# A change to a kernel

A Trainium2 kernel in raw Bass. Each change is traced through the code before it is run; then its result is given, and at the end why.

## The inputs

From the reference program:

~~~python
kernel_name = 'mk_hybrid_d1_jaxref_r8_99d317'
~~~

The reference program's inputs, by name, type and shape:

~~~text
L0_attn_a_x: float32 [16, 512, 128]
L0_attn_a_qkv_w: float32 [128, 384]
L0_attn_a_qkv_b: float32 [384]
L0_attn_a_out_w: float32 [128, 128]
L0_attn_a_out_b: float32 [128]
L0_attn_b_W_in: float32 [512, 128]
L0_attn_b_W_x: float32 [40, 256]
L0_attn_b_W_dt: float32 [256, 8]
L0_attn_b_b_dt: float32 [256]
L0_attn_b_A_log: float32 [256, 16]
L0_attn_b_W_bc: float32 [32, 256]
L0_attn_b_W_zy: float32 [256, 256]
L0_attn_b_W_mix: float32 [256, 256]
L0_attn_b_D: float32 [256]
L0_attn_b_ln_gamma: float32 [256]
L0_attn_b_ln_beta: float32 [256]
L0_attn_b_W_out: float32 [128, 256]
L0_ffn_router_w: float32 [8, 128]
L0_ffn_gate_w: float32 [8, 128, 256]
L0_ffn_gate_b: float32 [8, 256]
L0_ffn_up_w: float32 [8, 128, 256]
L0_ffn_up_b: float32 [8, 256]
L0_ffn_down_w: float32 [8, 256, 128]
L0_ffn_down_b: float32 [8, 128]
~~~

## The kernel

This version passes the check below. Parts that the changes do not touch are left out, as marked.

~~~python
from contextlib import ExitStack
import numpy as np
import concourse.bass as bass
from concourse import mybir
P = 128
F32 = mybir.dt.float32
BF16 = mybir.dt.bfloat16
U32 = mybir.dt.uint32
ALU = mybir.AluOpType
ACT = mybir.ActivationFunctionType
AX = mybir.AxisListType.X
B, T, DM = 16, 512, 128
TB = T // P
NH, HD = 16, 8
HG = 4
SCALE = HD ** -0.5
# ... lines 17 to 24 left out
DI, NS, DR = 256, 16, 8
DB = DI // P
# ... lines 27 to 50 stand in the diff
class Signal:
    def __init__(self, sem, before, turn, behind, unit=1):
        self.sem, self.n, self.unit = sem, (before, turn, behind), unit
        self.seen = [0, 0, 0]
        self.total = before + ITERS * turn + behind
    def up(self, at):
        self.seen[at.section] += 1
        return self.unit
    def count(self, at, k):
        before, turn, _ = self.n
        skipped = (0, before, before + ITERS * turn)[at.section]
        value = at.seq * (self.total * self.unit) + (skipped + k) * self.unit
        return value + at.turn * (turn * self.unit) if at.section == 1 else value
    def last(self, at):
        return self.count(at, self.seen[at.section])
def hybrid_kernel(nc, t, out):
    with ExitStack() as ctx:
        sems = []
        def sb(name, shape, dt=F32):
            return ctx.enter_context(nc.sbuf_tensor(name, shape, dt))
        def signal(name, before=0, turn=0, behind=0, unit=1):
            s = Signal(ctx.enter_context(nc.semaphore(name)), before, turn, behind, unit)
            sems.append((name, s))
            return s
        ps = ctx.enter_context(nc.psum_tensor("ps", [P, 8, 512], F32))
# ... lines 76 to 88 left out
        ident = w["ident"]
# ... lines 90 to 92 left out
        held = sb("held", [P, 32])
        gamma_s = sb("gamma_s", [P, DB])
# ... lines 95 to 103 stand in the diff
        stats = sb("stats", [P, TB, 6])
        meanvar = sb("meanvar", [P, TB, 2])
# ... lines 106 to 108 left out
        da = sb("da", [P, 2, NG, TH])
        region = da[:].rearrange("p f g t -> p (f g t)")
        used = [0]
        def piece(n):
            at, used[0] = used[0], used[0] + n
            assert used[0] <= NG * T
            return region[:, at:at + n]
        work = sb("work", [P, (NHID + PROD) * T])
# ... lines 117 to 124 stand in the diff
            return work[:, at * T:(at + n) * T].rearrange("p (k t) -> p k t", t=T)
        slots = piece(2 * TB * NH * QR // 2).bitcast(BF16).rearrange(
# ... lines 127 to 150 left out
        hid = ring(2, 4).rearrange("p (e f) t -> p e f t", f=FB)
        acc = work[:, 6 * T:7 * T].rearrange("p (b c) -> p b c", b=TB)
# ... lines 153 to 172 stand in the diff
        vn = yscT[:].rearrange("p h t -> p (h t)").rearrange("p (b d) -> p b d", b=HB)
        ytmp = sb("ytmp", [P, DB, TH])
# ... lines 175 to 179 left out
        prepared_v = ctx.enter_context(nc.semaphore("prepared_v"))
        x_loaded = signal("x_loaded", 1, unit=16)
        x_free = signal("x_free", 1)
# ... lines 183 to 189 stand in the diff
                self.std = signal(name + "_std", *n)
                self.xn = signal(name + "_xn", *(TB * k for k in n))
# ... lines 192 to 241 left out
        x_mixed_a = signal("x_mixed_a", 1)
        dl_abs = signal("dl_abs", 1)
        dl_relu = signal("dl_relu", 1)
        dl_exp = signal("dl_exp", 1)
        dl_ln = signal("dl_ln", 1)
# ... lines 247 to 253 stand in the diff
        bc_done = signal("bc_done", *front)
        ss_done = signal("ss_done", *front)
        nrm_done = signal("nrm_done", *front)
# ... lines 257 to 271 stand in the diff
        zvar = signal("zvar", *back)
        zstd = signal("zstd", *back)
        znmr = signal("znmr", *back)
        v_done = signal("v_done", *back)
        vt_done = signal("vt_done", *back)
        ytmp_done = signal("ytmp_done", 0, 2, 0)
# ... lines 278 to 282 left out
        bank = lambda n: ps[:, n, :]
# ... lines 284 to 287 left out
        half5 = ps[:, 5, :].rearrange("p (b c) -> p b c", b=HB)
        half6 = ps[:, 6, :].rearrange("p (b c) -> p b c", b=HB)
        n_loads = len(WEIGHTS) + 2
        block = ctx.enter_context(nc.Block())
        def begin_with(start, steps):
            seen = [list(s.seen) for _, s in sems]
            for step in range(steps):
                start(Place(0, 0), step)
            for (_, s), before in zip(sems, seen):
                s.seen[:] = before
        @block.sync
        def _(eng):
# ... lines 300 to 305 left out
            eng.dma_start(w_dt[DR:DR + 1, :], t["b_dt"]).then_inc(loaded, 16)
# ... lines 307 to 317 stand in the diff
            eng.dma_start(out_t[B - 1], x_out).then_inc(stored.sem, 16)
            eng.wait_ge(stored.sem, 16 * (B + 1))
# ... lines 320 to 323 left out
        def _(eng):
# ... lines 325 to 475 left out
            def ssm_inputs(at):
# ... lines 477 to 509 left out
                for cb in range(NCB):
                    if cb >= 4:
                        eng.wait_ge(da_ready.sem, da_ready.count(at, cb - 3))
# ... lines 513 to 521 left out
                eng.wait_ge(da_ready.sem, da_ready.count(at, NCB))
            def tokens(hf, tb, shift=1):
                at = (hf * HB + tb) * P + shift
                return slice(at, at + P)
            def front_x(at, hf, kf):
                if at.section or kf:
                    eng.wait_ge(c_copied.sem, c_copied.count(at, kf))
# ... lines 529 to 534 left out
            def front_y(at, hf, kf):
                eng.wait_ge(y_ready.sem, y_ready.count(at, kf + 1 if at.section else 1))
# ... lines 537 to 542 left out
                for tb in range(HB):
                    for h in range(DB):
                        mm = eng.matmul(half6[:, tb, :], yT[:, h, tokens(hf, tb)], mix_y[:, h, :],
                                        start=False, stop=(tb == HB - 1 and h == DB - 1))
# ... lines 547 to 571 stand in the diff
                    for h in range(DB):
                        mm = eng.matmul(half5[:, tb, h * P:(h + 1) * P],
                                        yscT[:, h, tb * P:(tb + 1) * P], ident[:], start=False,
                                        stop=(tb == HB - 1 and h == DB - 1))
                mm.then_inc(z_done.sem, z_done.up(at))
            def back_v(at, hf, kb):
                eng.wait_ge(v_done.sem, v_done.count(at, kb + 1))
                for h in range(DB):
                    for tb in range(HB):
                        mm = eng.transpose(ps[:, 5, h * TH + tb * P:h * TH + (tb + 1) * P],
                                           vn[:, tb, h * P:(h + 1) * P], ident[:])
# ... lines 583 to 636 stand in the diff
                            eng.wait_ge(y_ready.sem, y_ready.count(at, 1))
                            for e in range(DB):
                                gate_y(0, e)
                        back_d(at, hf)
# ... lines 641 to 647 stand in the diff
                    mm = eng.matmul(ps[:, 6 + e, hf * TH:(hf + 1) * TH],
                                    w["w_zy"][:, h, e * P:(e + 1) * P],
                                    yT[:, h, hf * TH:(hf + 1) * TH],
# ... lines 651 to 656 left out
            def ssm_output(at):
                eng.wait_ge(y_ready.sem, y_ready.count(at, 2))
# ... lines 659 to 671 left out
            with eng.Fori(0, B) as b:
                at = Place(b, 0)
# ... lines 674 to 686 stand in the diff
                mixture(at, Place(b + 1, 0))
        @block.scalar
        def _(eng):
# ... lines 690 to 693 left out
            def copy_turned(at, n, dst, src):
                eng.wait_ge(n.turned.sem, n.turned.count(at, 1))
                eng.activation(dst, src, ACT.Copy).then_inc(n.xnT.sem, n.xnT.up(at))
            def start(at, step):
# ... lines 698 to 701 left out
                if step >= 2:
# ... lines 703 to 705 left out
                    eng.activation(qk_slots[:, 0, :, s + 1:s + 3, :],
                                   qk_slots[:, 0, :, s:s + 1, :].broadcast_to([P, TB * NH, 2, HD]),
                                   ACT.Copy).then_inc(repeated_a.sem, repeated_a.up(at))
            def attention(at):
# ... lines 710 to 717 left out
                def copy_max(h):
                    eng.wait_ge(max_turned.sem, max_turned.count(at, h + 1))
                    eng.activation(heads[BIAS:BIAS + 2, h % QUAD, 0], ps[BIAS:BIAS + 2, 6, :],
                                   ACT.Copy).then_inc(max_copied.sem, max_copied.up(at))
                def exp(h, kb):
# ... lines 723 to 725 left out
                    eng.activation(probsT[:, h % HG, kb, :], bank(3 + (TB * h + kb) % 2), ACT.Exp,
                                   scale=SCALE).then_inc(exped.sem, exped.up(at))
# ... lines 728 to 745 left out
            def mixture(at, coming=None):
# ... lines 747 to 750 left out
                def silu(u):
# ... lines 752 to 755 left out
                    eng.activation(gs[:, u % 2, :], bank(u % 2), ACT.Silu,
                                                 bias=w["gate_b"][:, e, f:f + 1]
# ... lines 758 to 770 left out
            def ssm_inputs(at):
# ... lines 772 to 784 left out
                eng.activation(sp[1], sp[1], ACT.Exp, scale=-1.0).then_inc(dl_exp.sem, dl_exp.up(at))
                eng.wait_ge(dl_exp.sem, dl_exp.count(at, 1))
                eng.activation(sp[3], sp[1], ACT.Ln, bias=one[:]).then_inc(dl_ln.sem, dl_ln.up(at))
                eng.wait_ge(xmix_done.sem, xmix_done.count(at, 1))
                eng.activation(x_bc[:].rearrange("p b c -> p (b c)"), ps[:, 7, 0:P], ACT.Copy)
                eng.activation(x_mixed[:].rearrange("p b c -> p (b c)"),
                               ps[:, 0:2, :].rearrange("p k c -> p (k c)"), ACT.Copy
                               ).then_inc(x_mixed_a.sem, x_mixed_a.up(at))
# ... lines 793 to 804 stand in the diff
            def front_root(at, hf, kf):
                eng.wait_ge(ss_done.sem, ss_done.count(at, kf + 1))
                eng.activation(nrm[:], ss[:], ACT.Sqrt).then_inc(nrm_done.sem, nrm_done.up(at))
            def front_c(at, hf, kf):
                eng.wait_ge(c_rep.sem, c_rep.count(at, kf + 1))
# ... lines 810 to 851 stand in the diff
                    eng.activation(gz[:, e, :], bank(6 + e), ACT.Silu
                                   ).then_inc(z2_silu.sem, z2_silu.up(at))
            eng.wait_ge(loaded, 16 * n_loads)
            eng.activation(decay[:], w["a_log"][:], ACT.Exp).then_inc(prep_a, 1)
            eng.wait_ge(prepared, 1)
            begin_with(start, 2 + PARTS)
            with eng.Fori(0, B) as b:
                at = Place(b, 0)
# ... lines 860 to 874 stand in the diff
        def _(eng):
# ... lines 876 to 879 left out
            def moments(at, src, done, nb=TB, vchain=vchain):
                for tb in range(nb):
                    ins = eng.bn_stats(stats[:, tb, :], src[:, tb, :])
                ins.then_inc(vchain.sem, vchain.up(at))
                eng.wait_ge(vchain.sem, vchain.last(at))
                hold(eng)
                for tb in range(nb):
                    ins = eng.bn_aggr(meanvar[:, tb, :], stats[:, tb, :])
                ins.then_inc(done.sem, done.up(at))
# ... lines 889 to 891 left out
            def scale(at, n, src, chain):
                eng.wait_ge(n.std.sem, n.std.count(at, 1))
                eng.reciprocal(rstd[:], std[:]).then_inc(chain.sem, chain.up(at))
                eng.wait_ge(chain.sem, chain.last(at))
# ... lines 896 to 899 left out
            def start(at, step):
# ... lines 901 to 921 left out
                if step == 5:
# ... lines 923 to 930 left out
                    for half, (first, second, op) in enumerate(((even, odd, ALU.subtract), (odd, even, ALU.add))):
# ... lines 932 to 935 left out
                        ins = eng.tensor_tensor(r[:, half], ta, tc, op)
# ... lines 937 to 957 left out
                if step == 8:
                    for part, (low, high) in enumerate(K_SLOTS):
                        if part == PARTS - 1:
                            eng.wait_ge(part_done.sem, part_done.count(at, PARTS))
                        ins = eng.tensor_copy(
# ... lines 963 to 1013 left out
            def mixture(at, dst, ready, coming=None):
# ... lines 1015 to 1031 left out
                for tb in range(TB):
                    ins = eng.max(top[:, tb, :], rt[:, 2, tb, :])
# ... lines 1034 to 1036 left out
                for tb in range(TB):
                    ins = eng.max_index(topi[:, tb, :], top[:, tb, :], rt[:, 2, tb, :])
# ... lines 1039 to 1073 left out
                def add_expert(e):
                    eng.wait_ge(downed.sem, downed.count(at, e + 1))
                    to = dst if e == NE - 1 else acc
                    for tb in range(TB):
                        ins = eng.scalar_tensor_tensor(
# ... lines 1079 to 1104 left out
            def ssm_inputs(at):
                norm(at, n_ssm, x_res)
                eng.memset(yT[:], 0.0).then_inc(y_ready.sem, y_ready.up(at))
# ... lines 1108 to 1112 left out
                flat = delta[:].rearrange("p b c -> p (b c)")
                eng.tensor_scalar(flat, sp[1], -0.5, 1.0, ALU.mult, ALU.add
                                  ).then_inc(vchain.sem, vchain.up(at))
                eng.wait_ge(vchain.sem, vchain.last(at))
# ... lines 1117 to 1119 left out
                eng.wait_ge(vchain.sem, vchain.last(at))
                eng.tensor_tensor(sp[2], sp[2], flat, ALU.mult).then_inc(vchain.sem, vchain.up(at))
                eng.wait_ge(vchain.sem, vchain.last(at))
                eng.tensor_tensor(sp[2], sp[0], sp[2], ALU.subtract).then_inc(vchain.sem, vchain.up(at))
                eng.wait_ge(vchain.sem, vchain.last(at))
                eng.wait_ge(dl_ln.sem, dl_ln.count(at, 1))
                eng.tensor_tensor(flat, sp[2], sp[3], ALU.add).then_inc(dl_ready.sem, dl_ready.up(at))
                eng.wait_ge(dl_ready.sem, dl_ready.count(at, 1))
                front_bc(at, 0, 0)
# ... lines 1129 to 1161 stand in the diff
            def front_norm(at, hf, kf):
                eng.wait_ge(nrm_done.sem, nrm_done.count(at, kf + 1))
                eng.tensor_scalar(rn[:], nrm[:], EPS, None, ALU.max).then_inc(vchain.sem, vchain.up(at))
                eng.wait_ge(vchain.sem, vchain.last(at))
# ... lines 1166 to 1178 stand in the diff
            def back_norm(at, hf, kb):
                eng.wait_ge(zstd.sem, zstd.count(at, kb + 1))
                eng.reciprocal(rstd[:, 0:HB], std[:, 0:HB]).then_inc(vchain.sem, vchain.up(at))
                eng.wait_ge(vchain.sem, vchain.last(at))
                eng.scalar_tensor_tensor(
                    out=nmr[:, 0:HB], in0=meanvar[:, 0:HB, 0], scalar=-1.0, in1=rstd[:, 0:HB],
                    op0=ALU.mult, op1=ALU.mult).then_inc(znmr.sem, znmr.up(at))
            def back_y(at, hf, kb):
                eng.wait_ge(vt_done.sem, vt_done.count(at, kb + 1))
                eng.wait_ge(ytmp_done.sem, ytmp_done.count(at, kb + 1))
                for h in range(DB):
                    ins = eng.scalar_tensor_tensor(
                        out=yT[:, h, hf * TH + 1:(hf + 1) * TH + 1], in0=ps[:, 5, h * TH:(h + 1) * TH],
                        scalar=gamma_s[:, h:h + 1], in1=ytmp[:, h, :], op0=ALU.mult, op1=ALU.add)
                ins.then_inc(y_ready.sem, y_ready.up(at))
            def scan_unit(at, hf, ks, kb, kf):
                other = 1 - hf
                follows = kb is not None
                for p in range(NP):
# ... lines 1198 to 1207 stand in the diff
                        if p == DVE_NORM:
                            back_norm(at, other, kb)
# ... lines 1210 to 1220 stand in the diff
                    eng.wait_ge(z2_silu.sem, z2_silu.count(at, e + 1))
                    eng.tensor_tensor(gy[:, e, :], gz[:, e, :], yT[:, e, 1:T + 1], ALU.mult
# ... lines 1223 to 1231 left out
            eng.tensor_scalar(gamma_s[:], w["gamma"][:], STEP, None, ALU.mult)
            eng.tensor_scalar(beta_s[:], w["beta"][:], STEP, None, ALU.mult)
# ... lines 1234 to 1236 left out
            ins = eng.tensor_scalar(mix_y[:], w["w_mix"][:], -1.0, None, ALU.mult)
            ins.then_inc(prepared_v, 1)
            eng.wait_ge(prepared_v, 1)
# ... lines 1240 to 1249 stand in the diff
            with eng.Fori(0, B) as b:
                at = Place(b, 0)
# ... lines 1252 to 1258 left out
                with eng.Fori(0, ITERS) as i:
                    turn = Place(b, 1, i)
# ... lines 1261 to 1269 left out
        def _(eng):
            def scan_unit(at, hf, ks, ready, follows):
                if not follows:
                    eng.wait_ge(stored.sem, stored.count(at, 1))
# ... lines 1274 to 1293 stand in the diff
                scan_unit(at, 0, 0, 1, False)
                with eng.Fori(0, ITERS) as i:
                    turn = Place(b, 1, i)
# ... lines 1297 to 1303 left out
def kernel(**inputs):
# ... lines 1305 to 1313 left out
    sel = np.tile(np.eye(GC, dtype=np.float32), (NK, 1))
    arrays = {
        "x": a["L0_attn_a_x"],
        "ident": np.eye(P, dtype=np.float32), "sel": sel,
        "cosine": _rows(cosine), "sine": _rows(sine),
        "experts": wide(np.arange(NE, dtype=np.float32)),
# ... lines 1320 to 1326 stand in the diff
        "router": f("router_w").T,
# ... lines 1328 to 1343 left out
~~~

## The check

Each version is built for the chip and then run in the instruction-level simulator with its race detector on. The run must end, and the outputs must be finite and agree with the reference within bounds. A version can fail by a data race, a semaphore race, a deadlock, NaN or inf, wrong values, a read of memory that it has not written, or a refusal by the build. The simulator fills memory that was never written with NaN and refuses most reads of bytes that still belong to an earlier tile.

## Change 1, to the kernel above

~~~diff
--- before.py
+++ after.py
@@ -27,24 +27,26 @@
 GC = 32
 NK = P // GC
 NCB = DI // GC
-NMP = NS // (2 * NK)
-NP = NMP * NCB
-NG = 2 * NP
+NM = NS // NK
+NG = NM * NCB
+NP = NG // 2
+QP = NP // NM
 PROD = 8
 ITERS, STEP, EPS = 8, 0.99, 1e-5
 TH = T // 2
 HB = TH // P
 RING = (0, 1, 2, 4)
 NHID = 4
-PE_X, PE_Z, PE_V, PE_Y, PE_C, PE_D = 3, 5, 8, 10, 13, 14
+PE_X, PE_Z, PE_V, PE_Y, PE_C, PE_D = 7, 5, 8, 10, 14, 12
 DVE_VAR, DVE_NORM, DVE_Y, DVE_BC, DVE_BCN, DVE_DU = 3, 4, 6, 7, 8, 8
 FIRST_C = 4
 AHEAD = 2
 MAX_AT = 3
 PE_START, ACT_START = (1, 2, 3), (4, 7)
 DVE_START = ((1,), (2,), (3,), (4, 5), (6,), (7,), (8,), (9,))
-BATCH = NP // 4
-LAG = 2
+BATCH = 2
+NB = NP // BATCH
+LAG = 3
 class Place:
     def __init__(self, seq, section, turn=0):
         self.seq, self.section, self.turn = seq, section, turn
@@ -95,9 +97,7 @@
         beta_s = sb("beta_s", [P, DB])
         decay = sb("decay", [P, NG])
         mix_y = sb("mix_y", [P, DB, DI])
-        first_da = sb("first_da", [P, NG])
-        carry = sb("carry", [P, NG])
-        mix_yd = sb("mix_yd", [P, DB, DI])
+        hend = sb("hend", [P, NG])
         x_in = sb("x_in", [P, TB, DM])
         x_res = sb("x_res", [P, TB, DM])
         xnT = sb("xnT", [P, T])
@@ -117,8 +117,8 @@
         gate_w = sb("gate_w", [P, NE, DF])
         up_w = sb("up_w", [P, NE, DF])
         down_w = sb("down_w", [P, NE, FB, DM])
-        diag = sb("diag", [P, 2, HB, NS, P])
-        third = diag[:].rearrange("p f b n t -> p (f b n t)")
+        scan_in = sb("scan_in", [P, NM, HB, NCB, NK, GC])
+        third = scan_in[:].rearrange("p m b e k c -> p (m b e k c)")
         scr = third[:, 2048:6144]
         x_out = work[:, 8 * T:9 * T].rearrange("p (b c) -> p b c", b=TB)
         def ring(at, n):
@@ -153,20 +153,19 @@
         xT = ring(0, DB)
         yT = sb("yT", [P, DB, T + 1])
         x_mixed = sb("x_mixed", [P, TB, DI])
-        x_skip = sb("x_skip", [P, TB, DI])
+        skip_u = sb("skip_u", [P, 2, HB, DI])
         x_bc = sb("x_bc", [P, TB, 2 * NS])
         dtlow = sb("dtlow", [DR + 1, T])
         cT = dtlow[0:NE]
         delta = sb("delta", [P, TB, DI])
         sp = [scr[:, 1024 * k:1024 * (k + 1)] for k in range(4)]
-        bcs = sb("bcs", [P, HB, 2, NS])
         bcq = sb("bcq", [P, HB, 2, NS])
-        bcn = sb("bcn", [P, HB, 2, NS])
+        bcn = sb("bcn", [P, 2, HB, 2, NS])
         ss = sb("ss", [P, HB * 2])
         nrm = sb("nrm", [P, HB * 2])
         rn = sb("rn", [P, HB * 2])
         du = sb("du", [P, 2, HB, DI])
-        crep = sb("crep", [P, 2, NMP, T])
+        crep = sb("crep", [P, 2, NM, TH])
         hst = work[:, 0:NHID * T].rearrange("p (k t) -> p k t", t=T)
         prod = work[:, NHID * T:].rearrange("p (k t) -> p k t", t=T)
         yscT = sb("yscT", [P, DB, TH])
@@ -183,7 +182,7 @@
         experts_loaded = ctx.enter_context(nc.semaphore("experts_loaded"))
         out_ready = signal("out_ready", behind=1)
         stored = signal("stored", behind=1, unit=16)
-        vchain = signal("vchain", 51, 12, 20)
+        vchain = signal("vchain", 48, 10, 20)
         class Norm:
             def __init__(self, name, *n):
                 self.var = signal(name + "_var", *n)
@@ -247,7 +246,6 @@
         dl_ready = signal("dl_ready", 1)
         dl_rep = signal("dl_rep", NCB)
         da_ready = signal("da_ready", NCB)
-        da_saved = signal("da_saved", 1)
         da_cut = signal("da_cut", 1)
         y_ready = signal("y_ready", 1, 2, 2)
         front = (2, 2, 0)
@@ -257,15 +255,16 @@
         bc_normed = signal("bc_normed", *front)
         u_done = signal("u_done", *front)
         du_done = signal("du_done", *front)
+        skip_done = signal("skip_done", *front)
         c_rep = signal("c_rep", *front)
         c_copied = signal("c_copied", *front)
-        filled = signal("filled", *(NMP * n for n in front))
+        filled = signal("filled", NM + 1, 2 * NM, NM - 1)
         scan = (1, 2, 1)
         b_done = signal("b_done", *(NP * n for n in scan))
         scanned = signal("scanned", *(NP * n for n in scan))
-        carried = signal("carried", NP, NP)
+        ended = [signal(f"ended{k}", NP // NHID, NP // NHID, unit=16) for k in range(NHID)]
         prod_done = signal("prod_done", *(NP * n for n in scan))
-        nsummed = signal("nsummed", 4 - LAG, 2 * 4, 4 + LAG)
+        nsummed = signal("nsummed", NB - LAG, 2 * NB, NB + LAG)
         back = (0, 2, 2)
         ysc_copied = signal("ysc_copied", *back)
         z_done = signal("z_done", *back)
@@ -307,11 +306,28 @@
             eng.dma_start(down_b[:], t["down_b"]).then_inc(stored.sem, 16)
             for dst, name in ((gate_w, "gate_w"), (up_w, "up_w"), (down_w, "down_w")):
                 eng.dma_start(dst[:], t[name]).then_inc(experts_loaded, 16)
+            def keep_ends(at, ks):
+                for p in range(NP):
+                    eng.wait_ge(scanned.sem, scanned.count(at, NP * ks + p + 1))
+                    eng.dma_start(
+                        hend[:, 2 * p:2 * p + 2],
+                        hst[:, p % NHID, :].rearrange("p (s t) -> p s t", s=2)[:, :, TH - 1]
+                            ).then_inc(ended[p % NHID].sem, ended[p % NHID].up(at))
+            def loop_ends(b):
+                keep_ends(Place(b, 0), 0)
+                with eng.Fori(0, ITERS) as i:
+                    keep_ends(Place(b, 1, i), 1)
             with eng.Fori(0, B - 1) as b:
+                loop_ends(b)
                 eng.wait_ge(x_free.sem, b + 1)
                 eng.dma_start(x_in[:], x_t[b + 1]).then_inc(x_loaded.sem, 16)
                 eng.wait_ge(out_ready.sem, b + 1)
                 eng.dma_start(out_t[b], x_out).then_inc(stored.sem, 16)
+            begun = [list(e.seen) for e in ended]
+            for e in ended:
+                e.seen[:] = (0, 0, 0)
+            loop_ends(B - 1)
+            assert begun == [list(e.seen) for e in ended]
             eng.wait_ge(x_free.sem, B)
             eng.dma_start(x_in[:], x_t[B - 1]).then_inc(x_loaded.sem, 16)
             eng.wait_ge(out_ready.sem, B)
@@ -547,25 +563,21 @@
                 mm.then_inc(u_done.sem, u_done.up(at))
             def front_c(at, hf, kf):
                 eng.wait_ge(bc_normed.sem, bc_normed.count(at, kf + 1))
-                eng.wait_ge(du_done.sem, du_done.count(at, kf + 1))
-                for mp in range(NMP):
-                    for m in range(2):
-                        for tb in range(HB):
-                            c = m * TH + tb * P
-                            for k in range(NK):
-                                n = 2 * NK * mp + 2 * k + m
-                                mm = eng.matmul(
-                                    ps[GC * k:GC * (k + 1), 6 + mp, c:c + P],
-                                    bcn[:, tb, 1, n:n + 1].broadcast_to([P, GC]), ident[:],
-                                    start=(m == 0 and tb == 0), stop=(m == 1 and tb == HB - 1))
+                eng.wait_ge(skip_done.sem, skip_done.count(at, kf + 1))
+                for m in range(NM):
+                    for tb in range(HB):
+                        c = m % 2 * TH + tb * P
+                        for k in range(NK):
+                            n = NK * m + k
+                            mm = eng.matmul(
+                                ps[GC * k:GC * (k + 1), 6 + m // 2, c:c + P],
+                                bcn[:, hf, tb, 1, n:n + 1].broadcast_to([P, GC]), ident[:],
+                                start=(m % 2 == 0 and tb == 0), stop=(m % 2 == 1 and tb == HB - 1))
                 mm.then_inc(c_rep.sem, c_rep.up(at))
             def back_d(at, hf):
                 for tb in range(HB):
-                    eng.matmul(half5[:, tb, :], ident[:], x_skip[:, hf * HB + tb, :],
+                    eng.matmul(half5[:, tb, :], ident[:], skip_u[:, hf, tb, :],
                                start=(tb == 0), stop=False)
-                    for h in range(DB):
-                        eng.matmul(half5[:, tb, :], yT[:, h, tokens(hf, tb)], mix_yd[:, h, :],
-                                   start=False, stop=False)
             def back_z(at, hf, kb):
                 eng.wait_ge(ysc_copied.sem, ysc_copied.count(at, kb + 1))
                 for tb in range(HB):
@@ -583,54 +595,45 @@
                 mm.then_inc(vt_done.sem, vt_done.up(at))
             def sum_states(at, ks, j):
                 eng.wait_ge(prod_done.sem, prod_done.count(at, NP * ks + BATCH * (j + 1)))
-                for m in range(2):
-                    for q in range(BATCH):
-                        p = BATCH * j + q
-                        mp, h = p // NCB, p % NCB // 4
-                        mm = eng.matmul(ps[GC * q:GC * (q + 1), 3, h * TH:(h + 1) * TH],
-                                        w["sel"][:], prod[:, p % PROD, m * TH:(m + 1) * TH],
-                                        start=(p < 4 and m == 0), stop=(mp == NMP - 1 and m == 1 and h == 1))
+                for q in range(4):
+                    p = BATCH * j + q // 2
+                    mm = eng.matmul(ps[GC * q:GC * (q + 1), 3, j % 2 * TH:(j % 2 + 1) * TH],
+                                    w["sel"][:], prod[:, p % PROD, q % 2 * TH:(q % 2 + 1) * TH],
+                                    start=(j == 0), stop=(j == NB - 1))
                 mm.then_inc(nsummed.sem, nsummed.up(at))
-            def scan_input(at, hf, ks, p):
-                mp, cb = divmod(p, NCB)
-                out = ps[:, RING[p % 4], :].rearrange("p (m t) -> p m t", m=2)
-                for tb in range(HB):
-                    for k in range(NK):
-                        n = 2 * NK * mp + 2 * k
-                        mm = eng.matmul(out[GC * k:GC * (k + 1), :, tb * P:(tb + 1) * P],
-                                        du[:, hf, tb, GC * cb:GC * (cb + 1)], diag[:, hf, tb, n:n + 2, :],
-                                        start=(tb == 0), stop=(hf == 0 and tb == HB - 1))
-                if hf == 1:
-                    eng.wait_ge(carried.sem, carried.count(at, NP * (ks - 1) + p + 1))
-                    mm = eng.matmul(out[:, :, 0], ident[:], carry[:, 2 * p:2 * p + 2],
-                                    start=False, stop=True)
+            def scan_input(at, p):
+                m, j = divmod(p, QP)
+                for s in range(2):
+                    for tb in range(HB):
+                        c = s * TH + tb * P
+                        mm = eng.transpose(ps[:, RING[p % 4], c:c + P],
+                                           scan_in[:, m, tb, 2 * j + s].rearrange("p k c -> p (k c)"),
+                                           ident[:])
                 mm.then_inc(b_done.sem, b_done.up(at))
-            def scan_unit(at, hf, ks, fills, kb, kf):
+            def scan_unit(at, hf, ks, kb, kf):
                 other = 1 - hf
                 follows = kb is not None
                 for p in range(NP):
-                    if p % NCB == 0:
-                        eng.wait_ge(filled.sem, filled.count(at, NMP * fills + p // NCB + 1))
-                    if p == 0:
-                        eng.wait_ge(du_done.sem, du_done.count(at, fills + 1))
+                    if p % QP == 0:
+                        eng.wait_ge(filled.sem, filled.count(at, NM * ks + p // QP + (0 if follows else 1)))
                     if p >= 4 or follows:
                         eng.wait_ge(scanned.sem, scanned.count(at, NP * ks + p - 3))
-                    scan_input(at, hf, ks, p)
-                    if follows and p % 4 == 0 and p // 4 < LAG:
-                        sum_states(at, ks - 1, 4 - LAG + p // 4)
-                    if p == 8 and follows:
+                    scan_input(at, p)
+                    if follows and p % 2 == 0 and p // 2 < LAG:
+                        sum_states(at, ks - 1, NB - LAG + p // 2)
+                    if p == 2 * LAG and follows:
                         eng.wait_ge(ysc_copied.sem, ysc_copied.count(at, ks + 1))
-                    if p >= 8 and p % 4 == 0:
-                        sum_states(at, ks, (p - 8) // 4)
+                    if p >= 2 * LAG and p % 2 == 0:
+                        sum_states(at, ks, (p - 2 * LAG) // 2)
                     if p == PE_X and kf is not None:
                         front_x(at, other, kf)
                     if p == PE_Z and follows:
                         back_z(at, other, kb)
                     if p == PE_V and follows:
                         back_v(at, other, kb)
-                    if p == (PE_Y if follows else 4) and kf is not None:
+                    if p == (PE_Y if follows else 8) and kf is not None:
                         front_y(at, other, kf)
-                    if p == (PE_C if follows else 11) and kf is not None:
+                    if p == PE_C and kf is not None:
                         front_c(at, other, kf)
                     if p == PE_D:
                         if kf is None:
@@ -641,7 +644,7 @@
                     if kf is None and p == PE_D - 2:
                         gate_x()
                 if kf is None:
-                    for j in range(4 - LAG, 4):
+                    for j in range(NB - LAG, NB):
                         sum_states(at, ks, j)
             def gate_y(hf, e):
                 for h in range(DB):
@@ -674,13 +677,13 @@
                 attention(at)
                 mixture(at)
                 ssm_inputs(at)
-                scan_unit(at, 0, 0, 0, None, 1)
+                scan_unit(at, 0, 0, None, 1)
                 with eng.Fori(0, ITERS) as i:
                     turn = Place(b, 1, i)
-                    scan_unit(turn, 1, 0, -1, 0, 0)
-                    scan_unit(turn, 0, 1, 0, 1, 1)
+                    scan_unit(turn, 1, 0, 0, 0)
+                    scan_unit(turn, 0, 1, 1, 1)
                 at = Place(b, 2)
-                scan_unit(at, 1, 0, -1, 0, None)
+                scan_unit(at, 1, 0, 0, None)
                 back_z(at, 1, 1)
                 back_v(at, 1, 1)
                 ssm_output(at)
@@ -793,12 +796,11 @@
                 front_root(at, 0, 0)
                 for cb in range(NCB):
                     eng.wait_ge(dl_rep.sem, dl_rep.count(at, cb + 1))
-                    for mp in range(NMP):
-                        for m in range(2):
-                            g = 2 * (NCB * mp + cb) + m
-                            ins = eng.activation(da[:, :, g, :], bank(RING[cb % 4]).rearrange(
-                                "p (f t) -> p f t", f=2), ACT.Exp,
-                                                 scale=decay[:, g:g + 1])
+                    for m in range(NM):
+                        g = NCB * m + cb
+                        ins = eng.activation(da[:, :, g, :], bank(RING[cb % 4]).rearrange(
+                            "p (f t) -> p f t", f=2), ACT.Exp,
+                                             scale=decay[:, g:g + 1])
                     ins.then_inc(da_ready.sem, da_ready.up(at))
                     if cb == FIRST_C + 1:
                         front_c(at, 0, 0)
@@ -810,42 +812,68 @@
                 eng.activation(crep[:, hf].rearrange("p m t -> p (m t)"),
                                ps[:, 6:8, :].rearrange("p k c -> p (k c)"), ACT.Copy
                                ).then_inc(c_copied.sem, c_copied.up(at))
-            def fill(at, hf, mp):
-                for n in range(2 * NK * mp, 2 * NK * (mp + 1)):
-                    for tb in range(HB):
-                        ins = eng.activation(diag[:, hf, tb, n, :], ident[:], ACT.Copy,
-                                             scale=bcn[:, tb, 0, n:n + 1])
-                ins.then_inc(filled.sem, filled.up(at))
-            def front(at, hf, kf):
-                front_root(at, hf, kf)
+            def fill(at, hf, m, tb):
+                for k in range(NK):
+                    n = NK * m + k
+                    ins = eng.activation(
+                        scan_in[:, m, tb, :, k, :], du[:, hf, tb, :].rearrange("p (e c) -> p e c", c=GC),
+                        ACT.Copy, scale=bcn[:, hf, tb, 0, n:n + 1])
+                return ins
+            def front_fill(at, hf, ks, kf):
+                eng.wait_ge(du_done.sem, du_done.count(at, kf + 1))
                 eng.wait_ge(bc_normed.sem, bc_normed.count(at, kf + 1))
-                fill(at, hf, 0)
+                eng.wait_ge(b_done.sem, b_done.count(at, NP * ks + QP))
+                fill(at, hf, 0, 0)
+                fill(at, hf, 0, 1).then_inc(filled.sem, filled.up(at))
                 front_c(at, hf, kf)
-                fill(at, hf, 1)
-            def back(at, hf, kb, last):
-                cols = slice(hf * TH + 1, (hf + 1) * TH + 1)
-                eng.wait_ge(nsummed.sem, nsummed.count(at, LAG + 4 * kb))
+            def back_sum(at, hf, kb):
+                eng.wait_ge(nsummed.sem, nsummed.count(at, LAG + NB * kb))
                 eng.activation(yscT[:].rearrange("p h t -> p (h t)"), bank(3),
                                                  ACT.Copy).then_inc(ysc_copied.sem, ysc_copied.up(at))
-                if not last:
-                    for h in range(DB):
-                        ins = eng.activation(ytmp[:, h, :], yT[:, h, cols], ACT.Identity,
-                                             bias=beta_s[:, h:h + 1], scale=1.0 - STEP)
-                    ins.then_inc(ytmp_done.sem, ytmp_done.up(at))
+            def back_keep(at, hf, kb):
+                for h in range(DB):
+                    ins = eng.activation(ytmp[:, h, :], yT[:, h, hf * TH + 1:(hf + 1) * TH + 1],
+                                         ACT.Identity, bias=beta_s[:, h:h + 1], scale=1.0 - STEP)
+                ins.then_inc(ytmp_done.sem, ytmp_done.up(at))
+            def back_root(at, hf, kb):
                 eng.wait_ge(zvar.sem, zvar.count(at, kb + 1))
                 eng.activation(std[:, 0:HB], meanvar[:, 0:HB, 1], ACT.Sqrt, bias=eps[:]
                     ).then_inc(zstd.sem, zstd.up(at))
+            def back_v(at, hf, kb):
                 eng.wait_ge(znmr.sem, znmr.count(at, kb + 1))
                 for tb in range(HB):
                     ins = eng.activation(vn[:, tb, :], half5[:, tb, :], ACT.Identity,
                                          bias=nmr[:, tb:tb + 1], scale=rstd[:, tb:tb + 1])
                 ins.then_inc(v_done.sem, v_done.up(at))
-                if last:
-                    eng.wait_ge(vt_done.sem, vt_done.count(at, kb + 1))
-                    for h in range(DB):
-                        ins = eng.activation(yT[:, h, cols], ps[:, 5, h * TH:(h + 1) * TH], ACT.Identity,
-                                             bias=w["beta"][:, h:h + 1], scale=w["gamma"][:, h:h + 1])
-                    ins.then_inc(y_ready.sem, y_ready.up(at))
+            def back_last(at, hf, kb):
+                eng.wait_ge(vt_done.sem, vt_done.count(at, kb + 1))
+                for h in range(DB):
+                    ins = eng.activation(yT[:, h, hf * TH + 1:(hf + 1) * TH + 1],
+                                         ps[:, 5, h * TH:(h + 1) * TH], ACT.Identity,
+                                         bias=w["beta"][:, h:h + 1], scale=w["gamma"][:, h:h + 1])
+                ins.then_inc(y_ready.sem, y_ready.up(at))
+            def scan_unit(at, hf, ks, kb, kf):
+                other = 1 - hf
+                eng.wait_ge(b_done.sem, b_done.count(at, NP * (ks - 1) + 2 * QP))
+                fill(at, hf, 1, 0)
+                back_sum(at, other, kb)
+                fill(at, hf, 1, 1).then_inc(filled.sem, filled.up(at))
+                if kf is not None:
+                    back_keep(at, other, kb)
+                back_root(at, other, kb)
+                eng.wait_ge(b_done.sem, b_done.count(at, NP * (ks - 1) + 3 * QP))
+                fill(at, hf, 2, 0)
+                back_v(at, other, kb)
+                fill(at, hf, 2, 1).then_inc(filled.sem, filled.up(at))
+                eng.wait_ge(b_done.sem, b_done.count(at, NP * (ks - 1) + 4 * QP))
+                fill(at, hf, 3, 0)
+                if kf is not None:
+                    front_root(at, other, kf)
+                fill(at, hf, 3, 1).then_inc(filled.sem, filled.up(at))
+                if kf is not None:
+                    front_fill(at, other, ks, kf)
+                else:
+                    back_last(at, other, kb)
             def ssm_output(at):
                 for e in range(DB):
                     eng.wait_ge(z2_done.sem, z2_done.count(at, e + 1))
@@ -860,15 +888,18 @@
                 attention(at)
                 mixture(at)
                 ssm_inputs(at)
-                front(at, 1, 1)
+                front_root(at, 1, 1)
+                front_fill(at, 1, 0, 1)
                 with eng.Fori(0, ITERS) as i:
                     turn = Place(b, 1, i)
-                    for hf in range(2):
-                        back(turn, hf, hf, False)
-                        front(turn, hf, hf)
+                    scan_unit(turn, 1, 0, 0, 0)
+                    scan_unit(turn, 0, 1, 1, 1)
                 at = Place(b, 2)
-                back(at, 0, 0, True)
-                back(at, 1, 1, True)
+                scan_unit(at, 1, 0, 0, None)
+                back_sum(at, 1, 1)
+                back_root(at, 1, 1)
+                back_v(at, 1, 1)
+                back_last(at, 1, 1)
                 ssm_output(at)
                 mixture(at, Place(b + 1, 0))
         @block.vector
@@ -1129,33 +1160,26 @@
                 front_norm(at, 0, 0)
                 front_du(at, 0, 0)
                 eng.wait_ge(bc_normed.sem, bc_normed.count(at, 1))
-                for mp in range(NMP):
-                    half = slice(2 * NK * mp, 2 * NK * (mp + 1))
+                eng.wait_ge(du_done.sem, du_done.count(at, 1))
+                for m in range(NM):
                     for tb in range(HB):
                         ins = eng.tensor_tensor(
-                            diag[:, 0, tb, half, :],
-                            ident[:].rearrange("p (o t) -> p o t", o=1).broadcast_to([P, 2 * NK, P]),
-                            bcn[:, tb, 0, half].rearrange("p (n o) -> p n o", o=1).broadcast_to([P, 2 * NK, P]),
+                            scan_in[:, m, tb],
+                            du[:, 0, tb, :].rearrange("p (e o c) -> p e o c", o=1, c=GC
+                                                      ).broadcast_to([P, NCB, NK, GC]),
+                            bcn[:, 0, tb, 0, NK * m:NK * (m + 1)].rearrange(
+                                "p (o k u) -> p o k u", o=1, u=1).broadcast_to([P, NCB, NK, GC]),
                             ALU.mult)
                     ins.then_inc(filled.sem, filled.up(at))
-                eng.wait_ge(x_mixed_a.sem, x_mixed_a.count(at, 1))
-                eng.tensor_tensor(x_skip[:], x_mixed[:],
-                                  w["skip"][:].rearrange("p (o c) -> p o c", o=1).broadcast_to([P, TB, DI]),
-                                  ALU.mult).then_inc(vchain.sem, vchain.up(at))
             def cut_decay(at):
                 eng.wait_ge(da_ready.sem, da_ready.count(at, NCB))
-                eng.tensor_copy(first_da[:], da[:, 1, :, 0]).then_inc(da_saved.sem, da_saved.up(at))
-                eng.memset(da[:, 0, :, 0], 0.0)
-                eng.wait_ge(da_saved.sem, da_saved.count(at, 1))
-                eng.memset(da[:, 1, :, 0], 0.0).then_inc(da_cut.sem, da_cut.up(at))
+                eng.memset(da[:, 0, :, 0], 0.0).then_inc(da_cut.sem, da_cut.up(at))
                 eng.wait_ge(da_cut.sem, da_cut.count(at, 1))
             def front_bc(at, hf, kf):
                 eng.wait_ge(bc_done.sem, bc_done.count(at, kf + 1))
-                eng.tensor_copy(bcs[:].rearrange("p b k n -> p (b k n)"),
-                                                 ps[:, 7, 0:HB * 2 * NS]
-                                                     ).then_inc(vchain.sem, vchain.up(at))
-                eng.wait_ge(vchain.sem, vchain.last(at))
-                eng.tensor_tensor(bcq[:], bcs[:], bcs[:], ALU.mult).then_inc(vchain.sem, vchain.up(at))
+                both = ps[:, 7, 0:HB * 2 * NS]
+                eng.tensor_tensor(bcq[:].rearrange("p b k n -> p (b k n)"), both, both, ALU.mult
+                                  ).then_inc(vchain.sem, vchain.up(at))
                 eng.wait_ge(vchain.sem, vchain.last(at))
                 eng.tensor_reduce(ss[:], bcq[:].rearrange("p b k n -> p (b k) n"),
                                                  AX, ALU.add).then_inc(ss_done.sem, ss_done.up(at))
@@ -1166,13 +1190,18 @@
                 eng.reciprocal(rn[:], rn[:]).then_inc(vchain.sem, vchain.up(at))
                 eng.wait_ge(vchain.sem, vchain.last(at))
                 eng.tensor_tensor(
-                    bcn[:].rearrange("p b k n -> p (b k) n"), bcs[:].rearrange("p b k n -> p (b k) n"),
+                    bcn[:, hf].rearrange("p b k n -> p (b k) n"),
+                    ps[:, 7, 0:HB * 2 * NS].rearrange("p (v n) -> p v n", n=NS),
                     rn[:].rearrange("p (v o) -> p v o", o=1).broadcast_to([P, HB * 2, NS]), ALU.mult
                         ).then_inc(bc_normed.sem, bc_normed.up(at))
             def front_du(at, hf, kf):
                 eng.wait_ge(u_done.sem, u_done.count(at, kf + 1))
                 eng.tensor_tensor(du[:, hf], half6, delta[:, hf * HB:(hf + 1) * HB, :],
                                                  ALU.mult).then_inc(du_done.sem, du_done.up(at))
+                eng.tensor_tensor(
+                    skip_u[:, hf], half6,
+                    w["skip"][:].rearrange("p (o c) -> p o c", o=1).broadcast_to([P, HB, DI]),
+                    ALU.mult).then_inc(skip_done.sem, skip_done.up(at))
             def back_var(at, hf, kb):
                 eng.wait_ge(z_done.sem, z_done.count(at, kb + 1))
                 moments(at, half5, zvar, HB)
@@ -1198,10 +1227,25 @@
                     eng.wait_ge(b_done.sem, b_done.count(at, NP * ks + p + 1))
                     if p >= NHID or follows:
                         eng.wait_ge(prod_done.sem, prod_done.count(at, NP * ks + p - NHID + 1))
-                    eng.tensor_tensor_scan(
-                        hst[:, p % NHID, :],
-                        da[:, hf, 2 * p:2 * p + 2, :].rearrange("p m t -> p (m t)"), bank(RING[p % 4]),
-                        0.0, ALU.mult, ALU.add).then_inc(scanned.sem, scanned.up(at))
+                    end = ended[p % NHID]
+                    if hf == 0:
+                        if p >= NHID:
+                            eng.wait_ge(end.sem, end.count(at, p // NHID))
+                        eng.tensor_tensor_scan(
+                            hst[:, p % NHID, :],
+                            da[:, 0, 2 * p:2 * p + 2, :].rearrange("p s t -> p (s t)"),
+                            bank(RING[p % 4]), 0.0, ALU.mult, ALU.add
+                            ).then_inc(scanned.sem, scanned.up(at))
+                    else:
+                        if p < NHID:
+                            eng.wait_ge(end.sem, end.count(at, 0))
+                        for s in range(2):
+                            half = slice(s * TH, (s + 1) * TH)
+                            ins = eng.tensor_tensor_scan(
+                                hst[:, p % NHID, half], da[:, 1, 2 * p + s, :],
+                                ps[:, RING[p % 4], half], hend[:, 2 * p + s:2 * p + s + 1],
+                                ALU.mult, ALU.add)
+                        ins.then_inc(scanned.sem, scanned.up(at))
                     if follows:
                         if p == DVE_VAR:
                             back_var(at, other, kb)
@@ -1210,11 +1254,11 @@
                         if p == DVE_Y and kf is not None:
                             back_y(at, other, kb)
                     if kf is not None:
-                        if p == (DVE_BC if follows else 4):
+                        if p == (DVE_BC if follows else 6):
                             front_bc(at, other, kf)
-                        if p == (DVE_BCN if follows else 5):
+                        if p == (DVE_BCN if follows else 7):
                             front_norm(at, other, kf)
-                        if p == (DVE_DU if follows else 6):
+                        if p == (DVE_DU if follows else 8):
                             front_du(at, other, kf)
             def ssm_output(at):
                 for e in range(DB):
@@ -1240,10 +1284,6 @@
             for h in range(DB):
                 ins = eng.tensor_tensor(mix_y[:, h, h * P:(h + 1) * P], mix_y[:, h, h * P:(h + 1) * P],
                                         ident[:], ALU.add)
-            ins.then_inc(prepared_v, 1)
-            eng.wait_ge(prepared_v, 2)
-            for h in range(DB):
-                ins = eng.tensor_tensor(mix_yd[:, h, :], mix_y[:, h, :], w["skip"][:], ALU.mult)
             ins.then_inc(prepared, 1)
             eng.wait_ge(prepared, 1)
             begin_with(start, 10)
@@ -1274,20 +1314,16 @@
                     eng.wait_ge(da_cut.sem, da_cut.count(at, 1))
                 for p in range(NP):
                     eng.wait_ge(scanned.sem, scanned.count(at, NP * ks + p + 1))
-                    if hf == 0:
-                        eng.tensor_tensor(
-                            carry[:, 2 * p:2 * p + 2],
-                            hst[:, p % NHID, :].rearrange("p (m t) -> p m t", m=2)[:, :, TH - 1],
-                            first_da[:, 2 * p:2 * p + 2], ALU.mult
-                                ).then_inc(carried.sem, carried.up(at))
                     if p == 0:
                         eng.wait_ge(c_copied.sem, c_copied.count(at, ready))
                     if p % BATCH == 0 and (p >= PROD or follows):
                         eng.wait_ge(nsummed.sem, nsummed.count(
-                            at, 4 * ks + (p - PROD) // BATCH + 1 + (LAG if follows else 0)))
-                    eng.tensor_tensor(prod[:, p % PROD, :], hst[:, p % NHID, :],
-                                      crep[:, hf, p // NCB, :], ALU.mult
-                                      ).then_inc(prod_done.sem, prod_done.up(at))
+                            at, NB * ks + (p - PROD) // BATCH + 1 + (LAG if follows else 0)))
+                    eng.tensor_tensor(
+                        prod[:, p % PROD, :].rearrange("p (s t) -> p s t", s=2),
+                        hst[:, p % NHID, :].rearrange("p (s t) -> p s t", s=2),
+                        crep[:, hf, p // QP, :].rearrange("p (o t) -> p o t", o=1).broadcast_to([P, 2, TH]),
+                        ALU.mult).then_inc(prod_done.sem, prod_done.up(at))
             eng.wait_ge(loaded, 16 * n_loads)
             with eng.Fori(0, B) as b:
                 at = Place(b, 0)
@@ -1320,7 +1356,7 @@
         "qkv_w": a["L0_attn_a_qkv_w"], "qkv_b": wide(a["L0_attn_a_qkv_b"]),
         "out_w": a["L0_attn_a_out_w"], "out_b": wide(a["L0_attn_a_out_b"]),
         "w_in": b("W_in").T, "w_x": _rows(b("W_x").T),
-        "a_log": b("A_log").reshape(NCB, GC, NMP, NK, 2).transpose(3, 1, 2, 0, 4).reshape(P, NG),
+        "a_log": b("A_log").reshape(NCB, GC, NM, NK).transpose(3, 1, 2, 0).reshape(P, NG),
         "w_bc": _rows(b("W_bc").T), "w_zy": _rows(b("W_zy").T), "w_mix": _rows(b("W_mix").T),
         "skip": wide(b("D")), "gamma": b("ln_gamma").reshape(DB, P).T,
         "beta": b("ln_beta").reshape(DB, P).T, "w_out": _rows(b("W_out").T),
~~~

### Trace

1. Hunks in order.
- Constants: NM=4, NG=32, NP=16, QP=4, BATCH=2, NB=8, LAG=3; the slot numbers PE_X, PE_C and PE_D move.
- SBUF: `first_da`, `carry`, `mix_yd` go and `hend` comes; `diag` becomes `scan_in`; `x_skip` becomes `skip_u`; `bcs` goes; `bcn` gains a half axis; `crep` is reshaped.
- Signals: `vchain` 48/10/20; `skip_done` and four `ended` are new; `filled` is 5/8/3; `nsummed` is 5/16/11; `da_saved` and `carried` go.
- Sync queue: `keep_ends` DMAs copy the last state columns to `hend`.
- PE: `front_c`, `back_d`, `sum_states`, `scan_input`, `scan_unit` are rewritten (banks 0,1,2,4; 3; 5; 6,7).
- ACT: `da` indexing, `fill`, `front_fill`, split `back_*` functions, a new `scan_unit`.
- DVE: the first fill of `scan_in`, `cut_decay`, `front_bc`, `front_norm`, `front_du`, the scan in two forms.
- GpSimd: the carry multiply goes; `prod` broadcasts `crep`.
- Host: `a_log` is reordered.

2. Does space grow? `scan_in` has 4·2·8·4·32 = 8192 elements per partition; `diag` had 2·2·16·128 = 8192. `crep` stays at 2048. `x_skip` and `skip_u` are 1024 each. `mix_yd` (512) disappears. The total shrinks.

3. Is the new group index consistent? `scan_input` at p has m=p//4 and j=p%4, and reads cb=2j+s, so g=8m+2j+s=2p+s. ACT writes `da` at `g = NCB * m + cb`, and the scan reads `da[:, 0, 2 * p:2 * p + 2, :]`. The host reshape (NCB, GC, NM, NK) transposed (3,1,2,0) gives partition k·32+c and column 8m+cb. These agree.

4. Does bank 3 accumulate correctly? In `sum_states`, p=2j+q//2 and s=q%2, so g=4j+q and cb=4(j%2)+q. Each quadrant q gets channel block cb in column half j%2. `start=(j == 0)` clears the bank's bits in that quadrant. Then j=1 writes half 1 with the bits clear and overwrites, and j=2 onward adds. The Trainium skill's PSUM page describes this idiom: disjoint columns, with the first-matmul flag only on the first group. No fault here.

5. Is `skip_u` ready for `back_d`? DVE writes it in `front_du` and raises `skip_done`. PE waits for that in `front_c`, at p=14 of the unit before (or in `ssm_inputs`), before `back_d` at p=12 of the next unit. The rewrite is over D times u, where u sits in `half6`, so `back_d` needs no `mix_yd`.

6. Is `eng.tensor_tensor(bcq[:]..., both, both, ALU.mult` legal? `both = ps[:, 7, 0:HB * 2 * NS]` is a PSUM operand given twice as a tensor input. The Trainium skill's PSUM page says a VectorE instruction may take at most one tensor input from PSUM, and that a second reads as zeros with no error. So on the chip `ss` would be 0 and `rn` 1/EPS. The page names no build refusal. The site stays open as a value fault, or as a refusal if the builder checks it.

7. Are the `filled` counts right? In section 0, DVE raises it 4 times (once per m) and ACT's `front_fill(at, 1, 0, 1)` once, for a total of 5. A loop unit raises it for m=1,2,3 and once in `front_fill`: 4, so 8 per turn. Section 2 gives 3. All match 5/8/3. The two writers are ordered, since ACT waits for `du_done` 2, which DVE raises after its four fills.

8. Does the first loop unit make progress? Take turn 0, hf=1, ks=0, kb=0. PE's `scan_unit`:
- p=0: waits `filled.count(at, 0)` = 5, which is met. It then runs `scan_input(0)` and `sum_states(at, -1, 5)`, raising `nsummed` to 6. Section 0 left it at 5, since p=6,8,10,12,14 gave j=0..4.
- p=2: `sum_states(at, -1, 6)` raises `nsummed` to 7.
- p=4: 4 % QP is 0, so PE first waits `filled.count(at, NM * ks + p // QP + 0)` = 5+1 = 6. Only afterwards come `scan_input(4)` and, because 4//2 = 2 < LAG, `sum_states(at, -1, 7)`, which would raise `nsummed` to 8.

9. Who raises `filled` to 6? ACT's `scan_unit(turn, 1, 0, 0, 0)` runs: wait `b_done.count(at, NP * (ks - 1) + 2 * QP)` = 16-16+8 = 8 (already met), `fill(at, hf, 1, 0)` without an increment, `back_sum(at, other, kb)`, then `fill(at, hf, 1, 1).then_inc(filled.sem, ...)`. The last is the sixth increment. DVE raises `filled` only in `ssm_inputs`.

10. What does `back_sum` wait for? `nsummed.count(at, LAG + NB * kb)` = 5 + 3 + 0 = 8. Step 8 shows that 8 comes only from j=7, issued after PE's p=4 wait. So ACT waits for `nsummed` 8 while PE at p=4 waits for `filled` 6. PE cannot issue j=7 past its own wait, and the Trainium skill says ScalarE's queue is strict FIFO, so `fill(…, 1, 1)` cannot go ahead of `back_sum`.

11. Could another line break the ring? `nsummed` rises only in `sum_states`, which only PE runs. The final `for j in range(NB - LAG, NB)` loop runs only when `kf is None`. The first unit, with `follows` false, issues j up to 4 and no more. So nothing else can supply j=7. The old code had 4 sums and LAG 2, and its last delayed sum stood at p=4, ahead of the wait at p=8. The new spacing puts the third delayed sum at p=4, exactly the trip that waits for m=1.

12. Does section 0 reach this point? Unit 0 has PE's `front_y` at p=8 needing `scanned` 5, while DVE's `front_bc` comes after scan 6, so PE gets there. `front_c` at p=14 needs `scanned` 11 and `skip_done`, which DVE raises after p=8. In ACT, `front_fill` needs `b_done` 4, then `c_rep` from p=14. These all advance, so the loop is entered.

13. Do the `ended` waits bring an earlier stop? In unit 0, scan p=4 waits `end.count(at, 1)`, met by the sync queue's DMA after scan 0. In the hf=1 unit p<4 waits `count(at, 0)`, the four DMAs of unit 0. Each semaphore rises four times in section 0, matching NP//NHID. `loop_ends` issues them for every batch item, so this path advances.

14. Weighing. The cycle between PE at p=4 and ACT in `back_sum` in the first loop unit holds on every schedule. The double PSUM operand of step 6 could only come first as a build refusal, which no page supports; as a value fault it would show only at the end of a run that cannot end. The forecast is a deadlock.

Verdict before the run: it deadlocks (chance of passing: 3 in 100).

### Result

The version was refused by the build.

~~~text
ValueError: Your last dimension for work ap.ap=[[6144, 128], [256, 2]] isn't contiguous! This results in O(n) DMAs for 1 element each. Fix or silence with `dma_start(..., allow_slow_non_contiguous=True)` or `with nc.allow_non_contiguous_dma(reason=...)`, which add [1, 1] padding
  line 297, in hybrid_kernel: @block.sync
  line 321, in _: loop_ends(b)
  line 317, in loop_ends: keep_ends(Place(b, 0), 0)
  line 312, in keep_ends: eng.dma_start(
~~~

## Trying a fix

The message's pattern `[[6144, 128], [256, 2]]` is the source in `keep_ends`: 128 partitions of `work`, whose row is 12 * 512 = 6144 elements, then two elements TH = 256 apart, because `[:, :, TH - 1]` takes the last column of two states. The last dimension steps 256, so each element is its own transfer, and the build refuses it. The new DMA set this off. The repair must still fill `hend` and raise `ended` once per pair. A compute engine takes a step, and GpSimd already waits for each scan there, so the copy moves to it. Likely no other printed DMA does this. Steps 8 to 10 leave a deadlock, cured by filling m=1 before `back_sum`. Step 6 leaves two PSUM inputs, cured through `bcq`, which adds one `vchain` rise per `front_bc`.

~~~diff
--- before.py
+++ after.py
@@ -183,5 +183,5 @@
         out_ready = signal("out_ready", behind=1)
         stored = signal("stored", behind=1, unit=16)
-        vchain = signal("vchain", 48, 10, 20)
+        vchain = signal("vchain", 50, 12, 20)
         class Norm:
             def __init__(self, name, *n):
@@ -263,5 +263,5 @@
         b_done = signal("b_done", *(NP * n for n in scan))
         scanned = signal("scanned", *(NP * n for n in scan))
-        ended = [signal(f"ended{k}", NP // NHID, NP // NHID, unit=16) for k in range(NHID)]
+        ended = [signal(f"ended{k}", NP // NHID, NP // NHID) for k in range(NHID)]
         prod_done = signal("prod_done", *(NP * n for n in scan))
         nsummed = signal("nsummed", NB - LAG, 2 * NB, NB + LAG)
@@ -307,26 +307,9 @@
             for dst, name in ((gate_w, "gate_w"), (up_w, "up_w"), (down_w, "down_w")):
                 eng.dma_start(dst[:], t[name]).then_inc(experts_loaded, 16)
-            def keep_ends(at, ks):
-                for p in range(NP):
-                    eng.wait_ge(scanned.sem, scanned.count(at, NP * ks + p + 1))
-                    eng.dma_start(
-                        hend[:, 2 * p:2 * p + 2],
-                        hst[:, p % NHID, :].rearrange("p (s t) -> p s t", s=2)[:, :, TH - 1]
-                            ).then_inc(ended[p % NHID].sem, ended[p % NHID].up(at))
-            def loop_ends(b):
-                keep_ends(Place(b, 0), 0)
-                with eng.Fori(0, ITERS) as i:
-                    keep_ends(Place(b, 1, i), 1)
             with eng.Fori(0, B - 1) as b:
-                loop_ends(b)
                 eng.wait_ge(x_free.sem, b + 1)
                 eng.dma_start(x_in[:], x_t[b + 1]).then_inc(x_loaded.sem, 16)
                 eng.wait_ge(out_ready.sem, b + 1)
                 eng.dma_start(out_t[b], x_out).then_inc(stored.sem, 16)
-            begun = [list(e.seen) for e in ended]
-            for e in ended:
-                e.seen[:] = (0, 0, 0)
-            loop_ends(B - 1)
-            assert begun == [list(e.seen) for e in ended]
             eng.wait_ge(x_free.sem, B)
             eng.dma_start(x_in[:], x_t[B - 1]).then_inc(x_loaded.sem, 16)
@@ -857,6 +840,6 @@
                 eng.wait_ge(b_done.sem, b_done.count(at, NP * (ks - 1) + 2 * QP))
                 fill(at, hf, 1, 0)
+                fill(at, hf, 1, 1).then_inc(filled.sem, filled.up(at))
                 back_sum(at, other, kb)
-                fill(at, hf, 1, 1).then_inc(filled.sem, filled.up(at))
                 if kf is not None:
                     back_keep(at, other, kb)
@@ -1179,5 +1162,8 @@
                 eng.wait_ge(bc_done.sem, bc_done.count(at, kf + 1))
                 both = ps[:, 7, 0:HB * 2 * NS]
-                eng.tensor_tensor(bcq[:].rearrange("p b k n -> p (b k n)"), both, both, ALU.mult
+                squares = bcq[:].rearrange("p b k n -> p (b k n)")
+                eng.tensor_copy(squares, both).then_inc(vchain.sem, vchain.up(at))
+                eng.wait_ge(vchain.sem, vchain.last(at))
+                eng.tensor_tensor(squares, squares, both, ALU.mult
                                   ).then_inc(vchain.sem, vchain.up(at))
                 eng.wait_ge(vchain.sem, vchain.last(at))
@@ -1315,4 +1301,10 @@
                 for p in range(NP):
                     eng.wait_ge(scanned.sem, scanned.count(at, NP * ks + p + 1))
+                    if hf == 0:
+                        end = ended[p % NHID]
+                        eng.tensor_copy(
+                            hend[:, 2 * p:2 * p + 2],
+                            hst[:, p % NHID, :].rearrange("p (s t) -> p s t", s=2)[:, :, TH - 1]
+                                ).then_inc(end.sem, end.up(at))
                     if p == 0:
                         eng.wait_ge(c_copied.sem, c_copied.count(at, ready))
~~~

No DMA reads the stepped columns now. GpSimd raises each `ended` four times in section 0 and four per turn, as declared, and the vector queue's waits keep their counts. With m=1 filled first, PE passes p=4 and issues j=7, which frees `back_sum` before `back_z` at p=5. `vchain` becomes 48+2 and 10+2. The risks are a race over reused space in the left-out lines, and the build's handling of the scan's `hend` start value. Space does not grow. Chance of passing: 72 in 100.

The patched version passed the check.

The run confirms that the build now accepts the kernel and that it ends with right values (the patched version was not run on a chip). The patch cures the refusal and adds no wait to GpSimd. It gives up one part of the change: the end columns leave the sync queue and sit ahead of the products in GpSimd's queue. The `back_sum` and `bcq` hunks had no run of their own, so no run shows that either is needed.

## Why change 1 failed

The builder's rule decides the case: in a raw Bass kernel like this one, a DMA's last dimension must not be strided unless the call, or a `with nc.allow_non_contiguous_dma(...)` around it, allows otherwise. The Trainium skill's DMA page gives the reason: a strided last dimension lowers to one descriptor per element. Before the change GpSimd's carry multiply read the same stepped columns of `hst` as a compute operand, which this rule does not touch.

On a chip. The build refuses this version, so no program exists and nothing reaches a chip.

The trace in hindsight. Step 13 went wrong. It counted the `ended` increments and concluded "so this path advances", without writing out the DMA's source pattern. Step 1 listed the DMA, yet no later step tested its operands. Step 14 then considered only the double PSUM operand as a possible refusal, and its forecast of a deadlock was wrong, since the build refused the version first.

The ring of steps 8 to 11 recounts correctly, but the failing version never ran, because the build stops first. The patched version does not have it: ACT raises `filled` for m=1 before it enters `back_sum`, so PE gets past p=4 and issues j=7.

The doubled PSUM input of step 6 is absent there too. `tensor_copy` moves the operand to `bcq` first, and `vchain` grows to 50 and 12 for the added increment. No run shows what the builder says to the doubled form.

To carry over. When a change adds a DMA, write out its [step, count] pairs and check that the last dimension is contiguous, or that the code allows a stepped one explicitly, before counting its semaphores; a stepped pick between SBUF tensors, such as one column per block, can go to a compute engine instead.
